# A change to a kernel

A Trainium2 kernel in raw Bass. Each change is traced through the code before it is run; then its result is given, and at the end why.

## The inputs

From the reference program:

~~~python
kernel_name = 'mk_xattn_seq_d4_seqx_r8_170d8e'
~~~

The reference program's inputs, by name, type and shape:

~~~text
x: float32 [32, 56, 160]
ctx_768: float32 [32, 1500, 96]
L0_xattn_w_q: float32 [160, 160]
L0_xattn_w_k: float32 [96, 160]
L0_xattn_w_v: float32 [96, 160]
L0_xattn_w_k_dis: float32 [96, 160]
L0_xattn_w_v_dis: float32 [96, 160]
L0_xattn_w_out: float32 [160, 160]
L0_xattn_b_out: float32 [160]
L1_xattn_g1: float32 [160]
L1_xattn_be1: float32 [160]
L1_xattn_wq1: float32 [160, 1280]
L1_xattn_wk1: float32 [160, 1280]
L1_xattn_wv1: float32 [160, 1280]
L1_xattn_wo1: float32 [1280, 160]
L1_xattn_bo1: float32 [160]
L1_xattn_g2: float32 [160]
L1_xattn_be2: float32 [160]
L1_xattn_wq2: float32 [160, 1280]
L1_xattn_wk2: float32 [96, 1280]
L1_xattn_wv2: float32 [96, 1280]
L1_xattn_wo2: float32 [1280, 160]
L1_xattn_bo2: float32 [160]
L1_xattn_g3: float32 [160]
L1_xattn_be3: float32 [160]
L1_xattn_w_ff1: float32 [160, 1280]
L1_xattn_b_ff1: float32 [1280]
L1_xattn_w_ff2: float32 [640, 160]
L1_xattn_b_ff2: float32 [160]
L2_xattn_Wq: float32 [160, 160]
L2_xattn_Wk: float32 [96, 160]
L2_xattn_Wv: float32 [96, 160]
L2_xattn_Wq_ca: float32 [4, 160]
L2_xattn_Wk_ca: float32 [96, 160]
L2_xattn_Wv_ca: float32 [96, 160]
L2_xattn_Wout: float32 [160, 160]
L2_xattn_b_out: float32 [160]
L3_xattn_n1_g: float32 [160]
L3_xattn_n1_b: float32 [160]
L3_xattn_q1: float32 [160, 160]
L3_xattn_k1: float32 [160, 160]
L3_xattn_v1: float32 [160, 160]
L3_xattn_o1_w: float32 [160, 160]
L3_xattn_o1_b: float32 [160]
L3_xattn_n2_g: float32 [160]
L3_xattn_n2_b: float32 [160]
L3_xattn_q2: float32 [160, 160]
L3_xattn_k2: float32 [96, 160]
L3_xattn_v2: float32 [96, 160]
L3_xattn_o2_w: float32 [160, 160]
L3_xattn_o2_b: float32 [160]
L3_xattn_n3_g: float32 [160]
L3_xattn_n3_b: float32 [160]
L3_xattn_ff_w1: float32 [160, 1280]
L3_xattn_ff_b1: float32 [1280]
L3_xattn_ff_w2: float32 [640, 160]
L3_xattn_ff_b2: float32 [160]
~~~

## The kernel

This version passes the check below. Parts that the changes do not touch are left out, as marked.

~~~python
from contextlib import ExitStack
import numpy as np
import concourse.bass as bass
from concourse import mybir
F32 = mybir.dt.float32
F32R = mybir.dt.float32r
ACT = mybir.ActivationFunctionType
ALU = mybir.AluOpType
AX = mybir.AxisListType
B, T, D = 32, 56, 160
KEYS, DC = 1500, 96
PAIRS = B // 2
S = 64
NC = 12
KP = KEYS // NC
HF = D // 2
EPS = 1e-5
PIECE = 4 * KP
NPIECE = KEYS // PIECE
NLO = 6
HEADS = (20, 8, 20)
DH = (64, 20, 8)
CROSS_KEYS = (KEYS, KEYS - 4, KEYS)
NCA = 4
FF = 640
def groups(heads):
    return [(h, min(8, heads - h)) for h in range(0, heads, 8)]
class Signal:
    def __init__(self, sem, name, counts, credit):
        self.sem, self.name, self.counts, self.credit = sem, name, counts, credit
        self.seen = {}
    def __call__(self, t, k):
        before = self.credit + PAIRS * sum(self.counts[:t.ph])
        return self.sem, t.it * self.counts[t.ph] + (before + k)
    def end(self, ph):
        return self.sem, self.credit + PAIRS * sum(self.counts[:ph + 1])
class At:
    def __init__(self, ph, it, ahead=False):
        self.ph, self.it, self.ahead = ph, it, ahead
        self.heads = HEADS[ph]
        self.groups = groups(self.heads)
    def __add__(self, n):
        return At(self.ph, self.it + n)
COUNTS = {
# ... lines 45 to 74 left out
    def nothing(t, b=0, last=False):
        return iter(())
    pre = queries = split = context = maxima = normalise = hand = post = nothing
def xattn_stack(nc, a, sel, hmask, hmask32, out):
    es = ExitStack()
    with es:
        def sb(name, shape, dt=F32):
            return es.enter_context(nc.sbuf_tensor(name, shape, dt))
# ... lines 83 to 100 left out
        ctx_hi = sb("ctx_hi", [KP, 2, NC, DC + 1], F32R)
# ... lines 102 to 141 left out
        ps_s = es.enter_context(nc.psum_tensor("ps_s", [128, 2, 512], F32))
        ps_u = es.enter_context(nc.psum_tensor("ps_u", [128, 3, 512], F32))
        ps_c = es.enter_context(nc.psum_tensor("ps_c", [128, 1536], F32))
        sg = {n: Signal(es.enter_context(nc.semaphore(n)), n, c, cr) for n, (c, cr) in COUNTS.items()}
        f_loaded = es.enter_context(nc.semaphore("f_loaded"))
        w_loaded = es.enter_context(nc.semaphore("w_loaded"))
        l_loaded = es.enter_context(nc.semaphore("l_loaded"))
        consts = es.enter_context(nc.semaphore("consts"))
        wt_psum = es.enter_context(nc.semaphore("wt_psum"))
        wt_ready = es.enter_context(nc.semaphore("wt_ready"))
        wp_psum = es.enter_context(nc.semaphore("wp_psum"))
        wp_ready = es.enter_context(nc.semaphore("wp_ready"))
        scratch = nc.dram_tensor("x_between", (PAIRS, 128, D), F32, kind="Internal").ap()
        sums_d = nc.dram_tensor("sums", (1, 20 * T), F32, kind="Internal").ap()
        recs_d = nc.dram_tensor("recs", (1, 20 * T), F32, kind="Internal").ap()
# ... lines 157 to 177 left out
        def C(first, n_rows, bank, lo, n):
            return ps_c[first:first + n_rows, 512 * bank + lo:512 * bank + lo + n]
        def FC(c):
            return C(0, 128, *((2, 128 * c) if c < 4 else (1, 128) if c == 4 else (0, 128 * c - 640) if c < 9
                               else (1, 0)), 128)
        def E(first, n_rows, bank, lo, n):
            if bank == 2:
                return C(first, n_rows, 2, lo, n)
            return ps_u[first:first + n_rows, 1 + bank, lo:lo + n]
        def banks(t):
            return 2 if t.ph == 1 else 3
        def side_banks(t):
            return E if t.ph == 1 and not t.ahead else C
        N_CONSTS = 13
        MAX_TILES = ((9, 125), (4, 112), (9, 125))
# ... lines 193 to 203 left out
        FACTORS = (("L1_xattn_wq2", "L1_xattn_wk2", "L1_xattn_wv2", "L1_xattn_wo2"),
                   ("L2_xattn_Wq", "L2_xattn_Wk", "L2_xattn_Wv", "L2_xattn_Wout"),
                   ("L3_xattn_q2", "L3_xattn_k2", "L3_xattn_v2", "L3_xattn_o2_w"))
        def factor_views(ph):
            n = HEADS[ph] * DH[ph]
            fq = w_area[0:HF, 0:2 * n].rearrange("p (a n) -> p a n", a=2)
            fk = w_area[0:DC, 2 * n:3 * n]
            fv = w_area[0:DC, 3 * n:4 * n]
            fo = wo_stage if ph == 0 else w_area[:, 4 * n:4 * n + HEADS[ph] * D].rearrange("p (h n) -> p h n", n=D)
            fo = fo[0:DH[ph], 0:HEADS[ph], :]
            return fq, fk, fv, fo
        def factorT(ph, h):
            return w_area[0:DH[ph], 5120 + 352 * (h % 4):5120 + 352 * (h % 4) + 352]
        LN = ((("L1_xattn_g1", "L1_xattn_be1"), ("L1_xattn_g2", "L1_xattn_be2"), ("L1_xattn_g3", "L1_xattn_be3")),
# ... lines 218 to 220 left out
        BIAS = (("L0_xattn_b_out", "L1_xattn_bo1", "L1_xattn_bo2", "L1_xattn_b_ff2"),
                ("L2_xattn_b_out",),
                ("L3_xattn_o1_b", "L3_xattn_o2_b", "L3_xattn_ff_b2"))
        FFW = (("L1_xattn_w_ff1", "L1_xattn_b_ff1", "L1_xattn_w_ff2"), (),
               ("L3_xattn_ff_w1", "L3_xattn_ff_b1", "L3_xattn_ff_w2"))
        def halves(ap):
            return ap.rearrange("(a p) n -> p a n", a=2)
        def column(ap, n):
            return ap.rearrange("(a p o) -> p a o", a=n, o=1)
        def first_loads(ph):
            fq, fk, fv, fo = factor_views(ph)
            q, k, v, o = FACTORS[ph]
            return [(fq, halves(a[q])), (fk, a[k]), (fv, a[v]),
                    (fo, a[o].rearrange("(h d) n -> d h n", h=HEADS[ph]))]
# ... lines 235 to 255 left out
        def ff_loads(ph):
            w1, _, w2 = FFW[ph]
            return [(fw1, halves(a[w1])), (fw2, a[w2].rearrange("(c p) n -> p c n", c=5))]
        def late_loads():
            return [(l1_w[i], halves(a[n])) for i, n in enumerate(("L1_xattn_wq1", "L1_xattn_wk1", "L1_xattn_wv1"))]\
                + ff_loads(0)
        FIRST = [len(first_loads(ph)) for ph in range(3)]
        OTHER = [len(other_loads(ph)) for ph in range(3)]
        def factors_loaded(ph):
            return f_loaded, 16 * sum(FIRST[:ph + 1])
        def weights_loaded(ph):
            return w_loaded, 16 * sum(OTHER[:ph + 1])
        def late_loaded():
            return l_loaded, 16 * len(late_loads())
        def products_before(ph):
            return sum(HEADS[:ph])
        now = {"ph": 0, "count": False}
        def got(name, t, k):
            return sg[name](t, k)
        def sig(name):
            if now["count"]:
                sg[name].seen[now["ph"]] = sg[name].seen.get(now["ph"], 0) + 1
            return sg[name].sem, 1
        def per(name, t):
            return sg[name].counts[t.ph]
        PARTS = {
            "pre": ((40, 3, {4: 1, 7: 0.5, 8: 2, 14: 1, 16: 1.5, 18: 1.5, 22: 2, 27: 2, 34: 1, 35: 0.5, 37: 1, 38: 1.5,
                             39: 4, 40: 4.5}), (29, 3.5, {5: 2, 15: 1.5, 22: 0.5, 23: 2}), (20, 2.5, {2: 3, 6: 1.5, 7: 0.5, 11: 0.5, 15: 0.5, 19: 4, 20: 1})),
            "queries": ((6, 1, {}), (3, 3, {}), (6, 1, {})),
# ... lines 285 to 290 left out
        LEAD = {"split": 4}
        CUT = (18, 9, 3)
        LAST_NORM = (38, None, 18)
        POST = 16
        TAIL = 3
        def schedule(eng, side, main):
            def part(name, step, *args, last=None, **kw):
                length, weight, extra = PARTS[name][args[0].ph]
                def position(number):
                    return weight * (number + sum(e for k, e in extra.items() if k <= number))
                if last is not None:
                    kw["last"] = last
                return step(*args, **kw), position, position(length), LEAD.get(name, 0)
            def cut(steps, position, length, lead, last):
                pending = []
                def head():
                    number = next(steps, None)
                    while number is not None and number <= last:
                        yield number
                        number = next(steps, None)
                    pending.append(number)
                def tail():
                    number = pending[0]
                    while number is not None:
                        yield number
                        number = next(steps, None)
                return ((head(), position, position(last), 0),
                        (tail(), lambda n: position(n) - position(last), length - position(last), 0))
            def before(t, pre=None):
                if pre is None:
                    return [part("split", side.split, t), part("context", side.context, t, 1),
                            part("maxima", side.maxima, t, 1)]
                head, norm = [pre], []
                if t.ph != 1:
                    rest, norm = cut(*pre, LAST_NORM[t.ph])
                    head, norm = [rest], [norm]
                return head + [part("context", side.context, t, 0)] + norm + [part("queries", side.queries, t),
                                                                              part("maxima", side.maxima, t, 0)]
            def lane(parts, start=0.0, tail=0):
                slots = 2 * NC * len(groups(HEADS[now["ph"]])) - start - tail
                total = sum(length for _, _, length, _ in parts)
                pads, before_it = [], 0
                for _, _, length, lead in parts:
                    pads.append(max(0, (lead - start) * total - slots * before_it) / (slots + start - lead))
                    before_it += length
                scale = slots / max(1, total + sum(pads))
                placed = []
                for (f, position, length, _), pad in zip(parts, pads):
                    start += scale * pad
                    placed.append((f, position, start))
                    start += scale * length
                starts = [p[2] for p in placed] + [start]
                def positions():
                    for f, position, at in placed:
                        for number in f:
                            yield at + scale * position(number)
                return positions(), starts
            def apart(steps):
                return steps, []
            def weave(steps, *lanes):
                lanes = [positions for positions, _ in lanes]
                due = [next(x, None) for x in lanes]
                def advance(until=None):
                    while True:
                        ahead = [(at, k) for k, at in enumerate(due) if at is not None]
                        if not ahead or (until is not None and min(ahead)[0] > until):
                            return
                        k = min(ahead)[1]
                        due[k] = next(lanes[k], None)
                for n in steps:
                    if n:
                        advance(n)
                advance()
            def pair(t, first=False, last=False):
                norm = [] if first else [apart(side.normalise(t + (-1), 1))]
                parts = before(t)
                end = [] if first else [part("post", side.post, t + (-1))]
                end += [part("hand", side.hand, t)]
                if not last:
                    pre_a, pre_b = cut(*part("pre", side.pre, t + 1), CUT[t.ph])
                    end += [pre_a]
                if t.ph == 1:
                    weave(main(t, 0, first=first), lane(parts), lane(end, POST), *norm)
                else:
                    weave(main(t, 0, first=first), lane(parts + end), *norm)
                parts, start, tail = [], 0.0, 0
                if not last:
                    parts, tail = before(t + 1, pre_b), TAIL
                elif t.ph < 2:
                    parts, start = [part("pre", side.pre, At(t.ph + 1, 0, ahead=True))], POST + 4.0
                weave(main(t, 1, last=last), lane(parts, start, tail), apart(side.normalise(t, 0)))
            for ph in range(3):
                now.update(ph=ph)
                side.prologue(ph)
                t = At(ph, 0)
                if ph:
                    begin = [part("context", side.context, t, 0), part("queries", side.queries, t),
                             part("maxima", side.maxima, t, 0)]
                else:
                    begin = before(t, part("pre", side.pre, t, first=True))
                weave(iter(()), lane(begin))
                pair(t, first=True)
                for i in range(1, PAIRS - 1):
                    now.update(count=(i == 1))
                    pair(At(ph, i))
                now.update(count=False)
                pair(At(ph, PAIRS - 1), last=True)
                t = At(ph, PAIRS - 1)
                weave(iter(()), apart(side.normalise(t, 1)))
                weave(iter(()), lane([part("post", side.post, t, last=True)]))
        block = es.enter_context(nc.Block())
        @block.sync
        def _(sp):
            cr = a["ctx_768"].rearrange("(i b) (p c) d -> i b p (c d)", b=2, c=NC)
            cx = a["ctx_768"].rearrange("(i b) k d -> i b k d", b=2)
            xv = a["x"].rearrange("(i b) t d -> i b t d", b=2)
            ov = out.rearrange("(i b) t d -> i b t d", b=2)
            def one(ap):
                return ap.rearrange("o p n -> (o p) n")
            def load_weights(ph):
                for dst, src in first_loads(ph):
                    sp.dma_start(dst, src).then_inc(f_loaded, 16)
                with nc.allow_non_contiguous_dma(reason="gains and biases as columns, 640 B to 5 KB once a phase"):
                    for dst, src in other_loads(ph):
                        sp.dma_start(dst, src).then_inc(w_loaded, 16)
            def load_x(t):
                i = bass.ds(t.it, 1)
                sp.wait_ge(*got("x_taken", t, 0))
                if t.ph < 2:
# ... lines 420 to 433 left out
            def load_context(t, b):
                sp.wait_ge(*got("ctx_lo", t, NLO * b))
                sp.wait_ge(*got("ct_psum", t, 3 * b))
                sp.dma_start(ctx_raw[:, :], one(cr[bass.ds(t.it, 1), b, :, :])).then_inc(sg["cr_loaded"].sem, 16)
            def save_x(t):
                sp.wait_ge(*got("xp_ready", t, per("xp_ready", t)))
                i = bass.ds(t.it, 1)
                if t.ph < 2:
                    sp.dma_start(one(scratch[i, :, :]), x_out[:, :]).then_inc(sg["x_saved"].sem, 16)
                else:
                    for b in range(2):
                        sp.dma_start(one(ov[i, b, :, :]), x_out[S * b:S * b + T, :])\
                            .then_inc(sg["x_saved"].sem, 16)
            def normalise(t, b, last=False):
                tiles, n = t.heads // 2, T * t.heads
                tall = "o (p k) -> (o p) k"
                sp.wait_ge(*got("u_copied", t, len(t.groups) * (b + 1)))
                sp.dma_start(sums_d[0:1, 0:n].rearrange("o (h s) -> o h s", s=T), uT[DC:DC + 1, 0:t.heads, b, 0:T])\
                    .then_inc(sg["su_saved"].sem, 16)
                sp.wait_ge(*got("su_saved", t, 16 * (b + 1)))
                sp.dma_start(srec[:, 0:tiles], sums_d[0:1, 0:n].rearrange(tall, k=tiles))\
                    .then_inc(sg["su_loaded"].sem, 16)
                sp.wait_ge(*got("rec_ready", t, b + 1))
                sp.dma_start(recs_d[0:1, 0:n].rearrange(tall, k=tiles), srec[:, 0:tiles])\
                    .then_inc(sg["rc_saved"].sem, 16)
                if t.ph == 0 and b == 0:
                    sp.wait_ge(*got("rp_psum", t, 0))
                    if not last:
                        sp.wait_ge(*got("o_psum", t + 1, 1))
                elif t.ph == 0:
                    sp.wait_ge(*(got("xm_ready", At(1, 0), 1) if last else got("o_psum", t + 1, 2)))
                sp.wait_ge(*got("rc_saved", t, 16 * (b + 1)))
                sp.dma_start(rb[t.ph], recs_d[0:1, 0:n].broadcast_to([DC, n])).then_inc(sg["rb_loaded"].sem, 16)
            def load_next(ph):
                sp.wait_ge(*sg["xm_ready"].end(ph))
                load_weights(ph + 1)
                sp.wait_ge(*got("x_saved", At(ph, 1), 0))
                load_x(At(ph + 1, 0))
                load_context(At(ph + 1, 0), 0)
            for ph in range(3):
                def pair(t, first=False, last=False):
                    load_context(t, 1)
                    if not last:
                        load_x(t + 1)
                    if not first:
                        normalise(t + (-1), 1)
                    if not last:
                        load_context(t + 1, 0)
                    elif t.ph < 2:
                        load_next(t.ph)
                    if not first:
# ... lines 485 to 506 left out
        def _(pe):
            mm, tr = nc.tensor.matmul, nc.tensor.transpose
            def both(dst, lhsT, rhs, first=True, last=True):
                for i in range(2):
                    z = mm(dst, lhsT(i), rhs(i), start=(first and i == 0), stop=(last and i == 1))
                return z
            class side(Idle):
                @staticmethod
                def prologue(ph):
                    if ph == 0:
                        pe.sem_inc(sg["ct_psum"].sem, 1)
                        pe.sem_inc(sg["pv_done"].sem, 36)
                        pe.sem_inc(sg["rp_psum"].sem, 1)
                        pe.wait_ge(consts, N_CONSTS)
                    else:
                        pe.wait_ge(*sg["xp_ready"].end(ph - 1))
                    pe.wait_ge(*factors_loaded(ph))
                    fq, fk, fv, fo = factor_views(ph)
                    dh, n0 = DH[ph], products_before(ph)
                    def product(h):
                        f = factorT(ph, h)
                        pe.wait_ge(wt_ready, n0 + h + 1)
                        if n0 + h >= 2:
                            pe.wait_ge(wp_ready, n0 + h - 1)
                        for i in range(2):
                            mm(ps_u[0:HF, 1 + h % 2, DC * i:DC * i + DC], f[:, HF * i:HF * i + HF], f[:, 160:256],
                               start=True, stop=True)
                        mm(ps_u[0:DC, 1 + h % 2, 192:352], f[:, 256:352], fo[:, h, :],
                           start=True, stop=True).then_inc(wp_psum, 1)
                    for h in range(HEADS[ph]):
                        if n0 + h >= 2:
                            pe.wait_ge(wt_ready, n0 + h - 1)
                        for i in range(2):
                            tr(C(0, dh, h % 2, HF * i, HF), fq[:, i, dh * h:dh * h + dh], ident[0:HF, 0:HF])
                        tr(C(0, dh, h % 2, 160, DC), fk[:, dh * h:dh * h + dh], ident[0:DC, 0:DC])
                        tr(C(0, dh, h % 2, 256, DC), fv[:, dh * h:dh * h + dh], ident[0:DC, 0:DC])\
                            .then_inc(wt_psum, 1)
                        if h:
                            product(h - 1)
                    product(HEADS[ph] - 1)
                    pe.wait_ge(wp_ready, products_before(ph + 1))
                    pe.wait_ge(*weights_loaded(ph))
                @staticmethod
                def inputs(t):
                    pe.wait_ge(*got("cs_loaded", t, 96))
                    tr(side_banks(t)(0, DC, 0, 0, 128), cs[:, :], ident[:, :])
                    pe.wait_ge(*got("x_taken", t, 1))
                    for i in range(2):
                        z = tr(side_banks(t)(0, HF, 1, 128 * i, 128), x_mid[:, HF * i:HF * i + HF], ident[:, :])
                    z.then_inc(*sig("in_psum"))
                @staticmethod
                def norm(t, n, bank):
                    if n and not t.ahead:
                        pe.wait_ge(*got("ctl_ready", t, bank + 1))
                    pe.wait_ge(*got("xn_ready", t, n + 1))
                    for i in range(2):
                        z = tr(C(0, HF, bank, 128 * i, 128), xn[:, HF * i:HF * i + HF], ident[:, :])
                    z.then_inc(*sig("xn_psum"))
                @staticmethod
                def probs_T(t, n, tiles, bank):
                    pe.wait_ge(*got("p_ready" if t.ph == 0 else "s_exp", t, n + 1))
                    for k in range(tiles):
                        z = tr(side_banks(t)(0, 128, bank, 128 * k, 128), sm[:, 128 * k:128 * k + 128], ident[:, :])
                    z.then_inc(*sig("pt_psum"))
                @staticmethod
                def out_slots(t, n, tiles, vb, d, bank):
                    pe.wait_ge(*got("pt_ready", t, n + 1))
                    for b in range(2):
                        for k in range(tiles):
                            z = mm(side_banks(t)(S * b, S, bank, 2 * d * k, 2 * d), pT3[:, k, S * b:S * b + S],
                                   vb[:, b, 2 * k:2 * k + 2, :], start=True, stop=True)
                    z.then_inc(*sig("o_psum"))
                @staticmethod
                def out_T(t, n, m, bank):
                    pe.wait_ge(*got("o_ready", t, n + 1))
                    for i in range(2):
                        z = tr(side_banks(t)(0, HF, bank, 128 * i, 128), oz[:, HF * i:HF * i + HF], ident[:, :])
                    z.then_inc(*sig("ot_psum"))
                @staticmethod
                def project(t, m, w, bias, bank):
                    pe.wait_ge(*got("ot_ready", t, m + 1))
                    r = side_banks(t)(0, 128, bank, 0, D)
                    mm(r, ones[DC:DC + 1, :], rows[t.ph][:, D * bias:D * bias + D], start=True, stop=False)
                    both(r, lambda i: xT[:, i, :, :], lambda i: w[:, i, :], first=False).then_inc(*sig("rm_psum"))
                @staticmethod
                def resume(t):
                    pe.wait_ge(*got("ut_ready", t, -1))
                @staticmethod
                def pre(t, first=False):
                    yield 1
                    if t.ahead:
# ... lines 598 to 600 left out
                    elif not first:
                        if t.ph != 1:
                            pe.wait_ge(*got("mr_ready", t, 0))
                        pe.wait_ge(*got("xp_ready", t, -per("xp_ready", t)))
                    if t.ph == 0:
                        yield from side.pre_0(t)
# ... lines 607 to 771 left out
                def pre_2(t):
                    yield 2
                    side.norm(t, 0, 0)
                    yield 4
                    pe.wait_ge(*got("ht_ready", t, 1))
# ... lines 777 to 800 left out
                    side.out_T(t, 0, 0, 1)
                    yield 17
                    side.project(t, 0, l3_o, 0, 2)
                    yield 19
                    side.norm(t, 1, 0)
                @staticmethod
                def queries(t):
                    for g in range(t.heads // 4):
                        yield 1 + g
                        if g == 0:
                            pe.wait_ge(*got("ctl_ready", t, NPIECE))
                            if t.ph != 1:
                                pe.wait_ge(*got("ht_ready", t, 2))
                        if g >= banks(t):
                            pe.wait_ge(*got("ql_ready", t, g - banks(t) + 1))
                        for h in range(4):
                            w = DC * (4 * g + h)
                            z = both(C(0, DC, g % banks(t), 128 * h, 128), lambda i: w_m[:, i, w:w + DC],
                                     lambda i: hT[:, i, :, :])
                        z.then_inc(*sig("qt_psum"))
                @staticmethod
                def context(t, b):
                    for r in range(NPIECE):
                        yield 1 + r
                        if r == 0:
                            pe.wait_ge(*got("cr_loaded", t, 16 * (b + 1)))
                            if b == 0:
                                pe.wait_ge(*got("xm_ready", t, per("xm_ready", t)))
                                if t.ph == 1:
                                    pe.wait_ge(*got("mr_ready", t, 0))
                                if t.ph == 2 and isinstance(t.it, int) and t.it == 0:
                                    pe.wait_ge(*got("ht_ready", t, 2))
                        if r >= banks(t):
                            pe.wait_ge(*got("ctl_ready", t, NPIECE * b + r - banks(t) + 1))
                        for j in range(4):
                            c = 4 * r + j
                            z = tr(C(0, DC, r % banks(t), KP * j, KP), ctx_raw[:, DC * c:DC * c + DC], ident[0:KP, 0:KP])
                        z.then_inc(*sig("ct_psum"))
                @staticmethod
                def maxima(t, b):
                    tiles, wide = MAX_TILES[t.ph]
                    for k in range(tiles):
                        for r in range(NPIECE):
                            n = NPIECE * k + r
                            yield 1 + n
                            if n == 0:
                                pe.wait_ge(*got("ql_ready", t, per("ql_ready" if b else "qs_ready", t)))
                            if n < NPIECE:
                                last = max(x for x in range(NPIECE) if x % banks(t) == n % banks(t))
                                pe.wait_ge(*got("ctl_ready", t, NPIECE * b + max(n, last) + 1))
                            if n >= banks(t):
                                pe.wait_ge(*got("mp_ready", t, NPIECE * tiles * b + n - banks(t) + 1))
                            mm(C(0, wide, n % banks(t), 0, PIECE), q_hi[0:DC, b, wide * k:wide * k + wide],
                               ctxT_hi[0:DC, b, PIECE * r:PIECE * r + PIECE], start=True, stop=True)\
                                .then_inc(*sig("mp_psum"))
# ... lines 856 to 860 left out
                def post(t, last=False):
                    yield 1
                    pe.wait_ge(*got("ut_ready", t, 2))
                    if not last and t.ph != 1:
                        pe.wait_ge(*got("mr_ready", t, 4))
                    r = side_banks(t)(0, 128, 0, 0, D)
                    if t.ph != 1:
                        mm(r, ones[DC:DC + 1, :], rows[t.ph][:, D * (2 - t.ph // 2):D * (3 - t.ph // 2)], start=True, stop=False)
                    for h in range(t.heads):
                        z = mm(r, uT[0:DC, h, :, :], w_n[:, h, :], start=(t.ph == 1 and h == 0), stop=(h == t.heads - 1))
                    z.then_inc(*sig("rp_psum"))
                    if t.ph == 1:
# ... lines 873 to 891 left out
            def main(t, b, first=False, last=False):
                G = t.groups
                total = NC * len(G)
                before = total * b
                rows_ = DC + MAX_TILES[t.ph][0]
                def scores(n):
                    c, g = divmod(n, len(G))
                    h0, nh = G[g]
                    kp = KP if c < 8 or t.ph != 1 else KP - 1
                    q = slice(T * h0, T * (h0 + nh))
                    k = slice(KP * c, KP * c + kp)
                    dst = ps_s[0:kp, (before + n) % 2, 0:T * nh]
                    pe.wait_ge(*got("exp_done", t, before + n - 1))
                    mm(dst, ctxT_hi[0:rows_, b, k], q_hi[0:rows_, b, q], start=True, stop=False)
                    mm(dst, ctxT_hi[0:DC, b, k], q_lo[:, b, q], start=False, stop=False)
                    mm(dst, ctxT_lo[:, b, k], q_hi[0:DC, b, q], start=False, stop=True).then_inc(*sig("sc_psum"))
                def outputs(n):
                    c, g = divmod(n % total, len(G))
                    cb = b if n >= 0 else 1 - b
                    kp = KP if c < 8 or t.ph != 1 else KP - 1
                    w, s = T * G[g][1], (before + n) % 3
                    pe.wait_ge(*got("pl_ready", t, before + n + 1))
                    if c == 0:
                        pe.wait_ge(*got("u_copied", t, len(G) * (b - 1) + g + 1))
                    dst = ps_u[0:DC + 1, g, 0:w]
                    mm(dst, ctx_hi[0:kp, cb, c, :], p_hi[0:kp, s, 0:w], start=(c == 0), stop=False)
                    mm(ps_u[0:DC, g, 0:w], ctx_lo[0:kp, cb, c, :], p_hi[0:kp, s, 0:w], start=False, stop=False)
                    mm(dst, ctx_hi[0:kp, cb, c, :], p_lo[0:kp, s, 0:w],
                       start=False, stop=(c == NC - 1)).then_inc(*sig("pv_done"))
                for n in range(total + 2 if last else total):
                    yield 2 * n
                    if n == 0:
                        pe.wait_ge(*got("mr_ready", t, b + 1))
                        pe.wait_ge(*got("ctx_lo", t, NLO * (b + 1)))
                    if n < total:
                        scores(n)
                    yield 2 * n + 1
                    if n >= 2 or not first:
                        outputs(n - 2)
            schedule(pe, side, main)
        @block.vector
        def _(dve):
            V = nc.vector
            class side(Idle):
                @staticmethod
                def prologue(ph):
                    if ph == 0:
                        for s, n in (("x_taken", 1), ("cst_ready", 1), ("ut_ready", 2), ("x_handed", 1),
                                     ("xp_ready", 1)):
                            dve.sem_inc(sg[s].sem, n)
                        V.memset(ctxT_hi[DC:DC + 9, :, :].bitcast(F32), 1.0).then_inc(consts, 1)
                        V.memset(q_hi[0:DC, :, 20 * T:].bitcast(F32), 0.0).then_inc(consts, 1)
                    dh, n0 = DH[ph], products_before(ph)
                    for h in range(HEADS[ph]):
                        dve.wait_ge(wt_psum, n0 + h + 1)
                        if n0 + h >= 4:
                            dve.wait_ge(wp_psum, n0 + h - 3)
                        V.tensor_copy(factorT(ph, h), C(0, dh, h % 2, 0, 352)).then_inc(wt_ready, 1)
                    dve.wait_ge(*weights_loaded(ph))
                    dve.wait_ge(consts, N_CONSTS + (ph == 2))
                @staticmethod
                def take(t):
                    dve.wait_ge(*got("x_loaded", t, per("x_loaded", t)))
                    dve.wait_ge(*got("x_handed", t, 0))
                    V.tensor_copy(x_mid[:, :], x_in[:, :]).then_inc(*sig("x_taken"))
                @staticmethod
                def add(t, n, bank):
                    dve.wait_ge(*got("rm_psum", t, n + 1))
                    V.tensor_tensor(x_mid[:, :], x_mid[:, :], side_banks(t)(0, 128, bank, 0, D), ALU.add)\
                        .then_inc(*sig("xm_ready"))
                @staticmethod
                def norm(t, n):
                    if n == 0 and t.ph == 2:
                        dve.wait_ge(*got("x_taken", t, 1))
                    else:
                        dve.wait_ge(*got("xm_ready", t, n + (t.ph == 0)))
                    V.bn_stats(stats[:, :], x_mid[:, :]).then_inc(*sig("ln_stats"))
                    dve.wait_ge(*got("ln_stats", t, n + 1))
                    V.tensor_copy(count[:, :], stats[:, 0:1])
                    V.bn_aggr(mv[:, :], stats[:, :]).then_inc(*sig("ln_mean"))
                    dve.wait_ge(*got("ln_rstd", t, n + 1))
                    V.tensor_scalar(xn[:, :], x_mid[:, :], mv[:, 0:1], rstd[:, :], ALU.subtract, ALU.mult)\
                        .then_inc(*sig("xn_ready"))
# ... lines 975 to 998 left out
                def weigh(t, n, bank):
                    dve.wait_ge(*got("o_psum", t, n + 1))
                    dve.wait_ge(*got("s_rec", t, n + 1))
                    each = [128, t.heads, D // t.heads]
                    V.tensor_tensor(oz[:, :].rearrange("p (h d) -> p h d", h=t.heads),
                                    side_banks(t)(0, 128, bank, 0, D).rearrange("p (h d) -> p h d", h=t.heads),
                                    ssum[:, 0:t.heads].unsqueeze(2).broadcast_to(each), ALU.mult).then_inc(*sig("o_ready"))
                @staticmethod
                def v_blocks(t, vb, bank):
                    for par in range(2):
                        r = slice(S * par, S * par + S)
                        z = V.tensor_copy(vb[r, :, par::2, :], side_banks(t)(S * par, S, bank, 0, 160)
                                          .rearrange("p (b h d) -> p b h d", b=2, h=vb.shape[2] // 2))
                    z.then_inc(*sig("vb_ready"))
                @staticmethod
                def pre(t, first=False):
                    if t.ahead:
                        yield 1
                        dve.wait_ge(consts, N_CONSTS + (t.ph == 2))
                    if t.ph == 0:
                        yield from side.pre_0(t)
                    elif t.ph == 1:
                        yield from side.pre_1(t)
                    else:
                        yield from side.pre_2(t)
                @staticmethod
                def pre_0(t):
# ... lines 1026 to 1073 left out
                    side.add(t, 1, 0)
                    side.norm(t, 1)
                @staticmethod
                def pre_1(t):
# ... lines 1078 to 1123 left out
                def pre_2(t):
                    yield 1
                    side.take(t)
                    side.norm(t, 0)
                    yield 5
                    dve.wait_ge(*got("qkv_psum", t, 1))
# ... lines 1130 to 1142 left out
                    yield 14
                    side.weigh(t, 0, 0)
                    yield 18
                    side.add(t, 0, 2)
                    side.norm(t, 1)
                @staticmethod
                def queries(t):
                    for g in range(t.heads // 4):
                        yield 2 + g
                        dve.wait_ge(*got("qh_ready", t, g + 1))
                        q = slice(4 * T * g, 4 * T * (g + 1))
                        V.tensor_tensor(q_lo[:, 0, q].rearrange("p (h s) -> p h s", h=4),
                                        C(0, DC, g % banks(t), 0, 512).rearrange("p (h b s) -> p h b s", h=4, b=2)[:, :, 0, 0:T],
                                        q_hi[0:DC, 0, q].bitcast(F32).rearrange("p (h s) -> p h s", h=4),
                                        ALU.subtract).then_inc(*sig("ql_ready"))
                @staticmethod
                def split(t):
                    for g, (h0, n) in enumerate(t.groups):
                        yield 2 + g
                        dve.wait_ge(*got("qh_ready", t, per("qs_ready", t) + g + 1))
                        q = slice(T * h0, T * (h0 + n))
                        V.tensor_tensor(q_lo[:, 1, q], q_stage[:, q], q_hi[0:DC, 1, q].bitcast(F32), ALU.subtract)\
                            .then_inc(*sig("ql_ready"))
                @staticmethod
                def context(t, b):
                    yield 1
                    dve.wait_ge(*got("cr_loaded", t, 16 * (b + 1)))
                    V.tensor_copy(ctx_hi[:, b, :, 0:DC], ctx_raw[:, :].rearrange("p (c d) -> p c d", c=NC))\
                        .then_inc(*sig("ctx_hi"))
                    for r in range(NPIECE):
                        yield 2 + r
                        dve.wait_ge(*got("cth_ready", t, NPIECE * b + r + 1))
                        k = slice(PIECE * r, PIECE * r + PIECE)
                        V.tensor_tensor(ctxT_lo[:, b, k], C(0, DC, r % banks(t), 0, PIECE), ctxT_hi[0:DC, b, k].bitcast(F32),
                                        ALU.subtract).then_inc(*sig("ctl_ready"))
                @staticmethod
                def maxima(t, b):
                    tiles, wide = MAX_TILES[t.ph]
                    for k in range(tiles):
                        for r in range(NPIECE):
                            n = NPIECE * k + r
                            yield 2 + n
                            dve.wait_ge(*got("mp_psum", t, NPIECE * tiles * b + n + 1))
                            if t.ph == 1 and r == NPIECE - 1:
                                z = V.tensor_reduce(mpiece[0:wide, k, r:r + 1], C(0, wide, n % banks(t), 0, PIECE)
                                                    .rearrange("p (c s) -> p c s", c=4)[:, :, 0:KP - 1], AX.XY, ALU.max)
                            else:
                                z = V.tensor_reduce(mpiece[0:wide, k, r:r + 1], C(0, wide, n % banks(t), 0, PIECE),
                                                    AX.X, ALU.max)
                            z.then_inc(*sig("mp_ready"))
                    yield 3 * tiles + 2
                    dve.wait_ge(*got("mp_ready", t, NPIECE * tiles * (b + 1)))
                    V.tensor_reduce(mneg[0:wide, 0:tiles], mpiece[0:wide, 0:tiles, :], AX.X, ALU.max, negate=True)\
                        .then_inc(*sig("mx_ready"))
                    yield 3 * tiles + 4
# ... lines 1198 to 1203 left out
                @staticmethod
                def normalise(t, b):
                    tiles = t.heads // 2
                    yield 10
                    dve.wait_ge(*got("su_loaded", t, 16 * (b + 1)))
                    V.reciprocal(srec[:, 0:tiles], srec[:, 0:tiles]).then_inc(*sig("rec_ready"))
                    for g, (h0, n) in enumerate(t.groups):
                        yield POST - 1 + g
                        if g == 0:
                            dve.wait_ge(*got("rb_loaded", t, 16 * (b + 1)))
                        u = uT[0:DC, h0:h0 + n, b, 0:T]
                        z = V.tensor_tensor(u, u, rb[t.ph][:, T * h0:T * (h0 + n)].rearrange("p (h s) -> p h s", h=n),
                                            ALU.mult)
                    z.then_inc(*sig("ut_ready"))
                @staticmethod
                def hand(t):
                    yield 1
                    dve.wait_ge(*got("xp_ready", t, 0))
                    dve.wait_ge(*got("xm_ready", t, per("xm_ready", t)))
                    V.tensor_copy(x_post[:, :], x_mid[:, :]).then_inc(*sig("x_handed"))
                @staticmethod
                def add_post(t, n):
                    dve.wait_ge(*got("rp_psum", t, n + 1))
                    if n == 0:
                        dve.wait_ge(*got("x_handed", t, 1))
                    final = n + 1 == per("xp_ready", t)
                    if final:
                        dve.wait_ge(*got("x_saved", t, 0))
                    V.tensor_tensor((x_out if final else x_post)[:, :], x_post[:, :], side_banks(t)(0, 128, 0, 0, D), ALU.add)\
                        .then_inc(*sig("xp_ready"))
                @staticmethod
                def post(t, last=False):
# ... lines 1236 to 1255 left out
                    side.add_post(t, 1)
            def main(t, b, first=False, last=False):
                return iter(())
            schedule(dve, side, main)
        @block.gpsimd
        def _(pool):
            P = nc.gpsimd
# ... lines 1263 to 1269 left out
            def rsqrt(t, n, mean, var, out_, names):
                m, v, r = names
                pool.wait_ge(*got(m, t, n + 1))
                P.tensor_tensor(var[:, :], mean[:, 1:2], eps[:, :], ALU.add).then_inc(*sig(v))
                pool.wait_ge(*got(v, t, n + 1))
                P.tensor_tensor(out_[:, :], var[:, :], neghalf[:, :], ALU.pow).then_inc(*sig(r))
            class side(Idle):
                @staticmethod
                def prologue(ph):
                    if ph == 0:
                        pool.sem_inc(sg["ctx_lo"].sem, 1)
                        pool.sem_inc(sg["pl_ready"].sem, 2)
                @staticmethod
                def pre(t, first=False):
                    names = ("ln_mean", "ln_var", "ln_rstd")
                    if t.ph == 0:
# ... lines 1286 to 1289 left out
                    if t.ph == 2:
                        yield 1
                        if t.ahead:
                            pool.wait_ge(*sg["xm_ready"].end(1))
                            P.memset(vb_s[:, :], 0.0).then_inc(consts, 1)
                        rsqrt(t, 0, mv, ve, rstd, names)
# ... lines 1296 to 1298 left out
                def maxima(t, b):
                    n = NC // NLO
                    for j in range(NLO):
                        yield 1 + (1 if t.ph == 1 else 2) * j
                        if j == 0:
                            pool.wait_ge(*got("ctx_hi", t, b + 1))
                        P.tensor_tensor(ctx_lo[:, b, n * j:n * j + n, :],
                                        ctx_raw[:, n * DC * j:n * DC * (j + 1)].rearrange("p (c d) -> p c d", c=n),
                                        ctx_hi[:, b, n * j:n * j + n, 0:DC].bitcast(F32), ALU.subtract)\
                            .then_inc(*sig("ctx_lo"))
                @staticmethod
                def post(t, last=False):
                    if t.ph != 1:
                        yield 2
                        rsqrt(t, 0, mvF, veF, rstdF, ("lnf_mean", "lnf_var", "lnf_rstd"))
            def main(t, b, first=False, last=False):
                G = t.groups
                for n in range(NC * len(G)):
                    yield 2 * n + 2
                    c, g = divmod(n, len(G))
                    kp = KP if c < 8 or t.ph != 1 else KP - 1
                    w, k = T * G[g][1], NC * len(G) * b + n
                    pool.wait_ge(*got("exp_done", t, k + 1))
                    pool.wait_ge(*got("pv_done", t, k - 2))
                    P.tensor_tensor(p_lo[0:kp, k % 3, 0:w], p32[0:kp, k % 2, 0:w],
                                    p_hi[0:kp, k % 3, 0:w].bitcast(F32), ALU.subtract).then_inc(*sig("pl_ready"))
            schedule(pool, side, main)
        @block.scalar
        def _(act):
            A = nc.scalar.activation
            SHORT_SCALE = ((20 ** -0.5, 64 ** -0.5), (20 ** -0.5, 20 ** -0.5), (8 ** -0.5,))
            class side(Idle):
                @staticmethod
                def prologue(ph):
                    if ph == 0:
                        act.sem_inc(sg["exp_done"].sem, 2)
                        act.sem_inc(sg["u_copied"].sem, 3)
                    n0 = products_before(ph)
                    for h in range(HEADS[ph]):
                        act.wait_ge(wp_psum, n0 + h + 1)
                        A(w_m[:, :, DC * h:DC * h + DC],
                          ps_u[0:HF, 1 + h % 2, 0:2 * DC].rearrange("p (a n) -> p a n", a=2), ACT.Copy)
                        A(w_n[:, h, :], ps_u[0:DC, 1 + h % 2, 192:352], ACT.Copy).then_inc(wp_ready, 1)
                    act.wait_ge(*weights_loaded(ph))
                @staticmethod
                def norm(t, n, bank):
                    act.wait_ge(*got("xn_psum", t, n + 1))
                    for i in range(2):
                        z = A(hT[:, i, :, :], C(0, HF, bank, 128 * i, 128).rearrange("p (b s) -> p b s", b=2),
                              ACT.Identity, scale=gb[:, i, 2 * n:2 * n + 1], bias=gb[:, i, 2 * n + 1:2 * n + 2])
                    z.then_inc(*sig("ht_ready"))
                @staticmethod
                def exps(t, n, p):
                    act.wait_ge(*got("s_sub", t, n + 1))
                    A(p, p, ACT.Exp, scale=SHORT_SCALE[t.ph][n]).then_inc(*sig("s_exp"))
                @staticmethod
                def pre(t, first=False):
                    two = "p (a b s) -> p a b s"
                    if t.ahead:
# ... lines 1358 to 1449 left out
                def queries(t):
                    for g in range(t.heads // 4):
                        yield 1 + g
                        if g == 0:
                            act.wait_ge(*got("pv_done", t, -(per("pv_done", t) // 2)))
                        act.wait_ge(*got("qt_psum", t, g + 1))
                        q = slice(4 * T * g, 4 * T * (g + 1))
                        src = C(0, DC, g % banks(t), 0, 512).rearrange("p (h b s) -> p h b s", h=4, b=2)[:, :, :, 0:T]
                        A(q_stage[:, q].rearrange("p (h s) -> p h s", h=4), src[:, :, 1, :], ACT.Copy)\
                            .then_inc(*sig("qs_ready"))
                        A(q_hi[0:DC, 0, q].rearrange("p (h s) -> p h s", h=4), src[:, :, 0, :], ACT.Copy)\
                            .then_inc(*sig("qh_ready"))
                @staticmethod
                def split(t):
                    for g, (h0, n) in enumerate(t.groups):
                        yield 1 + g
                        if g == 0:
                            act.wait_ge(*got("sc_psum", t, 0))
                            act.wait_ge(*got("qs_ready", t, per("qs_ready", t)))
                        q = slice(T * h0, T * (h0 + n))
                        A(q_hi[0:DC, 1, q], q_stage[:, q], ACT.Copy).then_inc(*sig("qh_ready"))
                @staticmethod
                def context(t, b):
                    for r in range(NPIECE):
                        yield 1 + r
                        act.wait_ge(*got("ct_psum", t, NPIECE * b + r + 1))
                        A(ctxT_hi[0:DC, b, PIECE * r:PIECE * r + PIECE], C(0, DC, r % banks(t), 0, PIECE), ACT.Copy)\
                            .then_inc(*sig("cth_ready"))
# ... lines 1478 to 1493 left out
            def main(t, b, first=False, last=False):
                G = t.groups
                total = NC * len(G)
                def copy_out(b, some):
                    for g in some:
                        h0, nh = G[g]
                        if g == 0:
                            act.wait_ge(*got("rp_psum", t, 0 if b >= 0 else -per("rp_psum", t)))
                        act.wait_ge(*got("pv_done", t, total * b + total - len(G) + g + 1))
                        A(uT[:, h0:h0 + nh, b % 2, 0:T], ps_u[0:DC + 1, g, 0:T * nh].rearrange("p (h s) -> p h s", h=nh),
                          ACT.Copy).then_inc(*sig("u_copied"))
                for n in range(total):
                    yield 2 * n + 1
                    c, g = divmod(n, len(G))
                    kp = KP if c < 8 or t.ph != 1 else KP - 1
                    w, k = T * G[g][1], total * b + n
                    act.wait_ge(*got("sc_psum", t, k + 1))
                    act.wait_ge(*got("pl_ready", t, k - 1))
                    A(p32[0:kp, k % 2, 0:w], ps_s[0:kp, k % 2, 0:w], ACT.Exp, scale=DH[t.ph] ** -0.5)
                    act.wait_ge(*got("pv_done", t, k - 2))
                    A(p_hi[0:kp, k % 3, 0:w], ps_s[0:kp, k % 2, 0:w], ACT.Exp, scale=DH[t.ph] ** -0.5)\
                        .then_inc(*sig("exp_done"))
                    if n < 2 and not first:
                        yield 2 * n + 2
                        copy_out(b - 1, range(len(G) - 1, len(G)) if n else range(len(G) - 1))
                if last:
                    yield 2 * total + 2
                    copy_out(b, range(len(G)))
# ... lines 1522 to 1530 left out
def kernel(**inputs):
# ... lines 1532 to 1535 left out
    def give(name, v):
        v = np.ascontiguousarray(v)
        arrays[f"in_{name}"] = v
        return nc.dram_tensor(f"in_{name}", v.shape, mybir.dt.from_np(v.dtype), kind="ExternalInput").ap()
# ... lines 1540 to 1548 left out
    out = nc.dram_tensor("out", (B, T, D), F32, kind="ExternalOutput").ap()
# ... lines 1550 to 1553 left out
~~~

## The check

Each version is built for the chip and then run in the instruction-level simulator with its race detector on. The run must end, and the outputs must be finite and agree with the reference within bounds. A version can fail by a data race, a semaphore race, a deadlock, NaN or inf, wrong values, a read of memory that it has not written, or a refusal by the build. The simulator fills memory that was never written with NaN and refuses most reads of bytes that still belong to an earlier tile. The race detector takes semaphore waits and drains, with what follows from them, as order. Queue order serves between TensorE's matmuls and transposes, except in the row-tile case below; on another engine it does not order a compute instruction's write after an earlier compute instruction's read, whatever the distance. It also counts as data races, when nothing orders them, two engines on one PSUM bank and 32-partition quadrant, reads included; two matmuls from different row tiles of one tiling mode into one bank and quadrant; and two Pool instructions in which different Q7 cores both read or both write the same 16 partitions, the cores being counted from each operand's start partition. A wait on an engine's compute instruction covers its earlier compute instructions. Most reads of SBUF or PSUM bytes last written under another tensor's name are refused, padding included.

## Change 1, to the kernel above

~~~diff
--- before.py
+++ after.py
@@ -320,7 +320,7 @@
                 if pre is None:
                     return [part("split", side.split, t), part("context", side.context, t, 1),
                             part("maxima", side.maxima, t, 1)]
-                head, norm = [pre], []
+                head, norm = [pre] if pre else [], []
                 if t.ph != 1:
                     rest, norm = cut(*pre, LAST_NORM[t.ph])
                     head, norm = [rest], [norm]
@@ -373,12 +373,14 @@
                     weave(main(t, 0, first=first), lane(parts), lane(end, POST), *norm)
                 else:
                     weave(main(t, 0, first=first), lane(parts + end), *norm)
-                parts, start, tail = [], 0.0, 0
-                if not last:
-                    parts, tail = before(t + 1, pre_b), TAIL
+                lanes = []
+                if not last and t.ph == 1:
+                    lanes = [lane(before(t + 1, ()), 2.0, TAIL), lane([pre_b], 0.0, TAIL)]
+                elif not last:
+                    lanes = [lane(before(t + 1, pre_b), 0.0, TAIL)]
                 elif t.ph < 2:
-                    parts, start = [part("pre", side.pre, At(t.ph + 1, 0, ahead=True))], POST + 4.0
-                weave(main(t, 1, last=last), lane(parts, start, tail), apart(side.normalise(t, 0)))
+                    lanes = [lane([part("pre", side.pre, At(t.ph + 1, 0, ahead=True))], POST + 4.0)]
+                weave(main(t, 1, last=last), *lanes, apart(side.normalise(t, 0)))
             for ph in range(3):
                 now.update(ph=ph)
                 side.prologue(ph)
@@ -825,7 +827,8 @@
                         if r == 0:
                             pe.wait_ge(*got("cr_loaded", t, 16 * (b + 1)))
                             if b == 0:
-                                pe.wait_ge(*got("xm_ready", t, per("xm_ready", t)))
+                                if t.ph != 1 or t.it == 0:
+                                    pe.wait_ge(*got("xm_ready", t, per("xm_ready", t)))
                                 if t.ph == 1:
                                     pe.wait_ge(*got("mr_ready", t, 0))
                                 if t.ph == 2 and isinstance(t.it, int) and t.it == 0:
@@ -1167,6 +1170,8 @@
                 def context(t, b):
                     yield 1
                     dve.wait_ge(*got("cr_loaded", t, 16 * (b + 1)))
+                    if t.ph == 1 and b == 0 and t.it:
+                        dve.wait_ge(*got("pv_done", t, -(per("pv_done", t) // 2)))
                     V.tensor_copy(ctx_hi[:, b, :, 0:DC], ctx_raw[:, :].rearrange("p (c d) -> p c d", c=NC))\
                         .then_inc(*sig("ctx_hi"))
                     for r in range(NPIECE):
~~~

### Trace

1. Hunks in order.
- `before`: `head, norm = [pre] if pre else [], []`. An empty tuple gives an empty head.
- `pair`, second half: phase 1 when not last gets two lanes. `lane(before(t + 1, ()), 2.0, TAIL)` holds context(t+1,0), queries and maxima(t+1,0). `lane([pre_b], 0.0, TAIL)` holds the rest of pre. Other cases build one lane or none.
- PE `context`: the `xm_ready` wait for b = 0 is dropped in phase 1 when `t.it` is not 0.
- DVE `context`: phase 1, b = 0, it not 0 gains a `pv_done` wait before the write of `ctx_hi[:, 0]`.
- Touched, among others: `ps_c` banks 0 and 1, `ctx_raw`, `ctx_hi`, `ctx_lo`, `ctxT_hi`, `ctxT_lo`, `q_hi`, `q_lo`, `hT`.

2. Does the Python hold? The conditional binds tighter than the comma, so the line gives `([pre] or [], [])`. `()` is not None, so the early return is not taken. `t.ph != 1` is false, so `cut(*pre, ...)` never sees the empty tuple. In phases 0 and 2, `pre` is a non-empty tuple. The old last trip of phase 2 ran an empty lane; now it runs none. Phases 0 and 2 keep their `lane(..., 0.0, TAIL)`, and the ahead lane keeps start POST + 4.0 with tail 0. Closed.

3. Is `t.it` an int in both new tests? The scheduler calls `At(ph, 0)`, `for i in range(1, PAIRS - 1)` and `At(ph, PAIRS - 1)`, with `t + 1` adding ints. So `t.it == 0` and `t.it` are plain tests on these engines. `context(At(1,0),0)` in `begin` keeps its `xm_ready` wait. Trips it = 1..15 drop it.

4. The `pv_done` value. Phase 1 has one group (8 heads), so outputs give 12 increments a batch and 24 a pair; phase 0 gives 3 · 12 · 2 = 72. The prologue adds 36, taken as the credit. For t+1 = At(1,1) the threshold is 36 + 16 · 72 + 24 − 12 = 1200. At the start of phase 1 the count is 36 + 1152 = 1188, so 1200 means the 12 outputs of At(1,0), batch 0. At it = 8 it is 1188 + 192 − 12 = 1368, and at it = 15 it is 1188 + 360 − 12 = 1536; each closes batch 0 of the pair before.

5. Is `ctx_hi[:, 0]` safe from the two late outputs? `outputs(n - 2)` at n = 0 and 1 of `main(t, 1)` reads `cb = 1 - b = 0`, and those are increments 11 and 12. The new wait includes both. Pool's write of `ctx_lo[:, 0]` waits on `ctx_hi`, so it follows the same order. `ctx_lo` reads precede the final signalled matmul of each output.

6. Can the new wait deadlock? Outputs(-1) is issued at PE yield 3. PE context r = 2 waits `ctl_ready` 1, which needs DVE past the `pv_done` wait. If r = 2 were issued at a position of at most 3, PE would block before the matmul that frees DVE. The lane has 24 − 2 − 3 = 19 slots. r = 2 sits at 2 + scale · position(3). Context, queries (3 · 3 = 9) and maxima share the 19 slots. The PARTS entries of context and maxima are left out. Blocking needs scale · position(3) at or below 1; with a total near 30 the scale is about 0.6, and with weight 1 r = 2 falls near 3.9. r = 0 and r = 1 wait on nothing from DVE's new block. With the start of 2.0 there is likely room. Closed as likely, not proved.

7. Can the other in-order queues close a cycle? ACT context waits `ct_psum` before its copies, and those come from PE at the same step number. DVE piece r is at 2 + r, PE piece r + 2 at 3 + r. Pool maxima waits `ctx_hi` later in the lane, after Pool has issued the `pl_ready` that outputs(-1) needs. All engines compute lane positions from the same lengths, so the two lanes merge in the same order. The SP queue issues `load_context(t + 1, 0)` before the late normalise work, as it did.

8. What did the removed `xm_ready` wait protect? The `ps_c` banks. Phase 1 context uses `C` at r % 2, banks 0 and 1. Non-ahead phase 1 pre goes through `E`: banks 0 and 1 map to `ps_u` banks 1 and 2, and 2 maps to `ps_c` bank 2. Main outputs in phase 1 use only `ps_u` bank 0. The Trainium skill, in "PSUM — Partial Sum Buffer", treats engines on different banks as free of collision. The ahead pre uses `C`, and its it = 0 consumer keeps the wait. Earlier maxima(t,1) use of banks 0 and 1 is closed by the retained `mr_ready` wait at (t+1, 0), meaning all of t. The body of `pre_1` is left out, as is the tail of PE maxima; if both use `ps_c` bank 2, the new overlap would matter. Maxima(t,1) already ran beside `pre_a`, which suggests separate banks but does not show it.

9. Does queries still see its own `hT`? Queries waits `ctl_ready` NPIECE and, in phase 1, no `ht_ready`. Formerly all of pre stood ahead of context on ACT and DVE, so `ctl_ready` covered an `hT` write anywhere in pre. Now it covers only writes issued before those copies: all of `pre_a`, steps up to `CUT[1]` = 9, and early parts of `pre_b`. If `pre_1` wrote `hT` near its end, queries would read old or racing bytes. Printed hints point to an early write: `LAST_NORM` is None for phase 1, FFW and the queries wait treat phase 1 as having no second norm, and the visible `x_mid` transpose is in `inputs`, which waits only on `x_taken`. A single bias and a `post` started without one also fit branches that share one input. The deciding lines are left out.

10. Other overwrites. `ctxT_hi[:, 0]` is written by ACT after `ct_psum`, which follows on PE the batch 0 scores, all issued in `main(t, 0)`. `ctxT_lo` follows `cth_ready`. `q_hi[0]` and `q_lo[0]` follow `qt_psum`, later still. `q_stage` was last read by DVE split(t), ahead of the maxima(t,1) work that `mr_ready` closes on PE, and ACT waits `qt_psum` before rewriting it. `ctx_raw` reload waits on `ctx_lo` and `ct_psum`, unchanged. DVE reading `ctx_raw` while PE transposes it is two reads of SBUF.

11. Are `C` banks safe inside the new lane? Queries g = 0 waits all three `ctl_ready`, so both banks are empty; maxima waits `ql_ready` and `ctl_ready`, with `mp_ready` on reuse. `hand` still waits the full `xm_ready`, so `x_post` gets the finished `x_mid`.

12. Weighing: no printed line shows a fault. The riskiest new access is the early `ctx_hi[:, 0]` rewrite, closed by the added `pv_done` wait at half a pair. The open risk is an unseen late `hT` write or a shared `ps_c` bank 2, which would be a data race. The forecast is a pass.

Verdict before the run: it passes the check (chance of passing: 71 in 100).

### Result

The version passed the check. It also gave the right result on a Trainium2 chip.

## Why change 1 passed

A near version failed with a data race:

~~~text
RaceCondition: Single-core race (core 0)
WRITE(ctx_hi) without proper synchronization with prior op READ(ctx_hi) which is PE instruction #12594, but this WRITE is only synchronized with PE instructions through #12584.
Prior Instruction I-18548 :  PE Matmult out=[dt.float32@ps_u_set:[[1536, 97], [1, 448]]] in=[dt.float32r@p_lo_set+448:[[1344, 124], [1, 448]], dt.float32r@ctx_hi_set+970:[[2328, 124], [1, 97]]] start_tensor_calc=False stop_tensor_calc=False tile_size=(128, 128) tile_position=(0, 0)  update:S[pv_done]++1
[cut]
~~~

From that version to this one:

~~~diff
--- before.py
+++ after.py
@@ -376,5 +376,5 @@
                 lanes = []
                 if not last and t.ph == 1:
-                    lanes = [lane(before(t + 1, ()), 0.0, TAIL), lane([pre_b], 0.0, TAIL)]
+                    lanes = [lane(before(t + 1, ()), 2.0, TAIL), lane([pre_b], 0.0, TAIL)]
                 elif not last:
                     lanes = [lane(before(t + 1, pre_b), 0.0, TAIL)]
@@ -1171,4 +1171,6 @@
                     yield 1
                     dve.wait_ge(*got("cr_loaded", t, 16 * (b + 1)))
+                    if t.ph == 1 and b == 0 and t.it:
+                        dve.wait_ge(*got("pv_done", t, -(per("pv_done", t) // 2)))
                     V.tensor_copy(ctx_hi[:, b, :, 0:DC], ctx_raw[:, :].rearrange("p (c d) -> p c d", c=NC))\
                         .then_inc(*sig("ctx_hi"))
~~~

The riskiest access is DVE's early write of `ctx_hi[:, 0]` for pair t+1. In `main(t, 1)`, trips n = 0 and 1 still issue `outputs(-2)` and `outputs(-1)` with `cb = 1 - b`, which is 0. The near version's message names this read: offset 970 = 10 · 97 is batch 0, c = 10, and `p_lo` offset 448 is slot (12 − 2) % 3 = 1. That is `outputs(-2)`. DVE's knowledge of PE ended at #12584, before #12594.

The added `dve.wait_ge(*got("pv_done", t, -(per("pv_done", t) // 2)))` closes it. At (1, 1) it asks for 36 + 1152 + 24 − 12 = 1200, the count after all 12 outputs of batch 0 of pair 0, taking the credit as the prologue's 36. The deciding rule, from the check, is that a compute instruction's write needs a path of semaphore waits or drains from another engine's earlier read of the same bytes, and a wait on a PE compute instruction covers earlier PE compute ones.

In the passing kernel before, context stood after `pre_b` in one lane. Its waits likely supplied the path, but the body of `pre_1` is left out. With the lane start of 2.0 PE likely reaches piece r = 2, which waits `ctl_ready`, only after it issues `outputs(-1)`. No run shown here has the new wait with start 0.0, or start 2.0 without the wait.

The trace in hindsight. The forecast was right. Steps 4 and 5 decided it: threshold 1200 and the two late outputs recount correctly. Step 9 is false in "which waits only on `x_taken`": `inputs` also waits `cs_loaded` at 96. Step 8's "Non-ahead phase 1 pre goes through `E`" is unsupported: PE and ACT `norm` use `C` directly, and whether `pre_1` calls them is left out. Step 6 guessed a total near 30 and did not trace `pre_b` steps on PE that might wait on the blocked DVE. Steps 8, 9 and 10 leaned on unprinted `mr_ready` increments or `pre_1`. The pass settles the doubts over deadlock, late `hT` and `ps_c` for the checker; the separate chip run gave the right result.

To carry over. When a prefetch step is moved earlier in a software-pipelined loop, find the outputs that still run a trip or two late on the old buffer. Check that the overwriting engine waits on a count that includes the last of them, and that this wait cannot hold back the engine that must issue it.
